# A change to a kernel

A Trainium2 kernel in raw Bass. Each change is traced through the code before it is run; then its result is given, and at the end why.

## The inputs

The reference program's inputs, by name, type and shape:

~~~text
x: float32 [4, 256, 256]
ctx_2048: float32 [4, 256, 256]
g_xattn: float32 [2]
g_ffn: float32 [2]
L0_xattn_w: float32 [256]
L0_xattn_u: float32 [256]
L0_ffn_w_gate: float32 [1024, 256]
L0_ffn_w_up: float32 [1024, 256]
L0_ffn_w_down: float32 [256, 1024]
L1_xattn_Wq: float32 [256, 256]
L1_xattn_Wk: float32 [256, 256]
L1_xattn_Wv: float32 [256, 256]
L1_ffn_gate_w: float32 [64, 256]
L1_ffn_gu_w: float32 [64, 128, 256]
L1_ffn_dp_w: float32 [64, 256, 64]
L1_ffn_sh_gate_w: float32 [64, 256]
L1_ffn_sh_up_w: float32 [64, 256]
L1_ffn_sh_down_w: float32 [256, 64]
L1_ffn_sh_gate1_w: float32 [1, 256]
~~~

## The kernel

This version passes the check below. Parts that the changes do not touch are left out, as marked.

~~~python
from contextlib import ExitStack
import numpy as np
import concourse.bass as bass
from concourse import mybir
F32 = mybir.dt.float32
F16 = mybir.dt.float16
BF16 = mybir.dt.bfloat16
ALU = mybir.AluOpType
ACT = mybir.ActivationFunctionType
AX = mybir.AxisListType
P = 128
B, S, D = 4, 256, 256
NT = B * S
TT = NT // P
HT = TT // 2
HALF = NT // 2
DK = D // P
INNER = 1024
KI = INNER // P
HEADS, HD = 32, 8
GROUPS = HEADS // 4
E, EI = 64, 64
PAIRS = E // 2 + 1
TOPK = 8
LN_EPS = 1e-5
Q_EPS = 1e-5
RMS_EPS = 1e-6
MAGIC = 12582912.0
NEG = -1e38
EXP_LN = "natural_log_exp_and_others"
ACT_SCALE = 16.0
W_SCALE = 64.0
UNSCALE = 1.0 / (ACT_SCALE * W_SCALE)
ROUTING_SCALE = 2.0 ** -6
DOWN_UNSCALE = 1.0 / (ACT_SCALE * W_SCALE * ROUTING_SCALE * W_SCALE)
def bass_flamingo(nc, x_in, ctxT_in, wkv_in, g_in, ffn_in, proj_in, gate_in, gu_in, dp_in,
                  identf_in, identh_in, routing, out):
    with ExitStack() as stack:
        def sb(name, shape, dt=F32):
            return stack.enter_context(nc.sbuf_tensor(name, shape, dt))
        def sem(name):
            return stack.enter_context(nc.semaphore(name))
        x = sb("x", [P, TT, D])
        identf = sb("identf", [P, P])
        identh = sb("identh", [P, P], F16)
        wkv = sb("wkv", [P, 2, DK])
        gates = sb("gates", [P, 4])
        tg = sb("tg", [P, 4])
        ntg = sb("ntg", [P, 4])
        magic = sb("magic", [P, 2])
        ones = sb("ones", [P, P])
        xn = sb("xn", [P, TT, D])
# ... lines 53 to 62 stand in the diff
        vaug = sb("vaug", [P, TT, HEADS, HD + 1])
        ctxT = sb("ctxT", [P, DK, NT])
        ctxH = sb("ctxH", [P, DK, NT], F16)
        ctxL = sb("ctxL", [P, DK, NT], F16)
        proj = sb("proj", [P, DK, 3 * D])
        projH = sb("projH", [P, DK, 3 * D], F16)
        projL = sb("projL", [P, DK, 3 * D], F16)
        gate = sb("gate", [P, DK, E + 1])
        gateH = sb("gateH", [P, DK, E + 1], F16)
        gateL = sb("gateL", [P, DK, E + 1], F16)
        kc = sb("kc", [P, HT, D])
        sq = sb("sq", [P, 2, D])
        ss = sb("ss", [P, HT * HEADS])
        rep = sb("rep", [P, 2, HEADS, 4, HD], F16)
        regA = sb("regA", [P, 16384])
        regB = sb("regB", [P, 9856])
        def cut(region, start, words):
            return region[:, start:start + words]
        kT = cut(regA, 0, DK * NT).rearrange("p (h t) -> p h t", h=DK)
        fst = [cut(regA, 2048, 2048), cut(regA, 4096, 2048), cut(regB, 6144, 2048)]
        CH = 2 * S
        names = ["A2", "E2", "A", "E", "NO", "EV"]
        wk = {n: cut(regA, 6144 + 1024 * i, 1024).rearrange("p (b n) -> p b n", b=2)
              for i, n in enumerate(names)}
        st = {n: cut(regA, 12288 + 1032 * i, 1028).rearrange("p (b s n) -> p b s n", b=2, s=2)
              for i, n in enumerate(["O", "Pn", "Qn"])}
        QT = cut(regA, 0, 4096).bitcast(F16).rearrange("p (g t) -> p g t", g=GROUPS)
        NE = 4
        Ex = cut(regA, 6144, NE * 1024).rearrange("p (b j n) -> p b j n", b=NE, j=2)
        NO = 3
        oT = cut(regA, 10240, NO * 2048).rearrange("p (b g n) -> p b g n", b=NO, g=GROUPS)
        sgm = cut(regA, 6144, 1024).rearrange("p (b n) -> p b n", b=2)
        inter = cut(regA, 7168, 1024).rearrange("p (b n) -> p b n", b=2)
        inH = cut(regA, 8192, 512).bitcast(F16).rearrange("p (b n) -> p b n", b=2)
        inL = cut(regA, 8704, 512).bitcast(F16).rearrange("p (b n) -> p b n", b=2)
        NR = 4
        route = cut(regA, 14336, NR * HALF).rearrange("p (b n) -> p b n", b=NR)
        accS = cut(regA, 12288, 2048).rearrange("p (h t) -> p h t", h=DK)
        LG = cut(regB, 0, 320).rearrange("p (t e) -> p t e", t=HT)
# ... lines 102 to 125 left out
        amax = sb("amax", [P, TT])
        qs = sb("qs", [P, TT])
        rqs = sb("rqs", [P, TT])
        sgs = sb("sgs", [P, TT])
        sus = sb("sus", [P, TT])
        rhs = sb("rhs", [P, TT])
        tiny = sb("tiny", [P, 8])
        so = sb("so", [P, TT])
# ... lines 134 to 138 left out
        rden = sb("rden", [P, HEADS])
# ... lines 140 to 151 left out
        v_ord = sem("v_ord")
        a_ord = sem("a_ord")
        g_ord = sem("g_ord")
        const_set = sem("const_set")
        tanh_done = sem("tanh_done")
        var_ready = sem("var_ready")
        root_ready = sem("root_ready")
        xn_ready = sem("xn_ready")
# ... lines 160 to 229 left out
        CHUNKS = [(p, 0) for p in range(NW)] + [(p, 1) for p in range(NW)]
        CHUNKS += [(p, h) for p in range(NW, PAIRS - NW) for h in range(2)]
        CHUNKS += [(p, 0) for p in range(PAIRS - NW, PAIRS)] + [(p, 1) for p in range(PAIRS - NW, PAIRS)]
        NCH = len(CHUNKS)
        LAST_USE = [max(c for c in range(NCH) if CHUNKS[c][0] == p) for p in range(PAIRS)]
        FETCH_AT = {}
        for c in range(2, NCH + 1):
# ... lines 237 to 240 left out
        FIRST_DONE = max(c for c in range(NCH) if CHUNKS[c][1] == 0)
        NORM_TILES = [(0, 4), (4, 8), (0, 4), (4, 8), (0, 4), (4, 6), (6, 8), (0, 4), (4, 8)]
# ... lines 243 to 245 left out
        def normed_rows(q):
            return sum(b - a for i, (a, b) in enumerate(NORM_TILES[:q]) if i not in FFN_NORMS)
        def halves_before(q):
            return DK * SPLIT_NORMS.index(q)
        VECTOR_ROWS = (8, 9)
        ROW_RUNS = [(0, 4), (4, 8), (8, 10), (10, 12), (12, 14), (14, 16)]
        BESIDE = {
            0: [("project", 10), ("stats", 5)], 1: [("project", 11), ("norm", 5)], 2: [("rows", 3), ("turn", 5)],
            3: [("split", 10), ("split", 11), ("project", 12)], 4: [("turn_rows", 10), ("project", 13)],
            5: [("turn_rows", 11), ("rows", 4)], 6: [("stats", 6), ("split", 12), ("split", 13)],
            7: [("norm", 6), ("turn_rows", 12)], 8: [("turn_rows", 13)], 9: [("turn", 6)], 10: [("project", 14)],
            11: [("project", 15)], 12: [("rows", 5)], 13: [("split", 14), ("split", 15)], 14: [("turn_rows", 14)],
            15: [("turn_rows", 15)], 16: [("heads_out", 0)], 17: [("heads_out", 1)],
            18: [("heads_out", 2)], 19: [("heads_out", 3)], 20: [("stats", 7)], 21: [("norm", 7)],
            22: [("turn", 7)], 23: [("logits", 0)], 24: [("weigh", 0)], 25: [("turn_weights", 0)],
# ... lines 261 to 263 left out
        BESIDE_EXPERTS = {
            0: [("heads_out", 6)], 1: [("heads_out", 7), ("stats", 8)], 2: [("norm", 8)], 3: [("turn", 8)],
            4: [("logits", 1)], 5: [("weigh", 1)], 6: [("turn_weights", 1)],
# ... lines 267 to 269 left out
        NG = B * GROUPS
        block = stack.enter_context(nc.Block())
        @block.sync
        def _(sp):
# ... lines 274 to 296 left out
            sp.wait_ge(x2_done, TT)
# ... lines 298 to 302 left out
            for c in range(NCH):
                p, h = CHUNKS[c]
                for q in range(NW + NS, PAIRS):
                    if c == FETCH_AT[q - NS] + 3:
                        load_pair(q)
                if c == NW:
                    store_routing(1)
                if c >= NR:
                    sp.wait_ge(inter_ready, c - NR + 1)
                for i in range(2):
                    row = min(2 * p + i, E)
                    sp.dma_start(route[i * EI:(i + 1) * EI, c % NR, :],
                                 routing[row:row + 1, h * HALF:(h + 1) * HALF].broadcast_to([EI, HALF])
                                 ).then_inc(ld_route[c % NR], 16)
            for h in range(2):
                sp.wait_ge(out_ready, HT * (h + 1))
                sp.dma_start(out_rows[:, HT * h:HT * (h + 1), :], x[:, HT * h:HT * (h + 1), :]).then_inc(out_done, 16)
            sp.wait_ge(out_done, 32)
        @block.gpsimd
        def _(pool):
            def clamp(m):
                pool.wait_ge(fz_ready, m + 1)
                nc.gpsimd.tensor_scalar(fst[m], fst[m], MAGIC + 1.0, MAGIC - 1.0,
                                        ALU.min, ALU.max).then_inc(fclamped, 1)
            def differences(c):
                h, s = c // 2, c % 2
                O = st["O"][:, s]
                k = kT[:, s, h * CH:(h + 1) * CH].rearrange("p (b n) -> p b n", b=2)
                view = {n: wk[n][:, s, :].rearrange("p (b n) -> p b n", b=2) for n in names}
                pool.wait_ge(scan_done, c + 1)
                nc.gpsimd.tensor_tensor(view["A2"], O[:, :, 0:S], O[:, :, 1:S + 1], ALU.subtract).then_inc(diff_done, 1)
                nc.gpsimd.tensor_tensor(view["E2"], k, O[:, :, 1:S + 1], ALU.subtract).then_inc(diff_done, 1)
                nc.gpsimd.tensor_tensor(view["A"], O[:, :, 0:S], view["NO"], ALU.subtract).then_inc(diff_done, 1)
                nc.gpsimd.tensor_tensor(view["E"], k, view["NO"], ALU.subtract).then_inc(diff_done, 1)
            def split(n):
                keys = n < TT
                pool.wait_ge(repH, n + 1)
                R = rep[:, n % 2]
# ... lines 341 to 355 stand in the diff
            def post(ins):
                done[0] += 1
# ... lines 358 to 372 stand in the diff
                                     accum_out=asum[:, m:m + 1]).then_inc(abs_done, 1)
                act.wait_ge(abs_done, m + 1)
            def to_integers(m):
                act.wait_ge(ws_ready, 1)
                nc.scalar.activation(fst[m], fst[m], ACT.Identity, bias=magic[:, 0:1],
                                     scale=rws[:, m:m + 1]).then_inc(fz_ready, 1)
            def drop_magic(m):
                act.wait_ge(fclamped, m + 1)
                nc.scalar.activation(fw[:, 2048 * m:2048 * (m + 1)], fst[m], ACT.Identity,
                                     bias=magic[:, 1:2]).then_inc(fw_ready, 1)
            def exponentials(c, which=range(4)):
                s = c % 2
                for i, (n, b) in enumerate((("A2", wkv[:, 0, s:s + 1]), ("E2", 0.0), ("A", 0.0), ("E", wkv[:, 1, s:s + 1]))):
                    if i not in which:
                        continue
                    act.wait_ge(diff_done, 4 * c + i + 1)
                    nc.scalar.activation(wk[n][:, s, :], wk[n][:, s, :], ACT.Exp, bias=b).then_inc(exp_done, 1)
            def reciprocal_guess(c):
                s = c % 2
                act.wait_ge(den_ready, c + 1)
                post(nc.scalar.activation(wk["A"][:, s, :], wk["EV"][:, s, :], ACT.Ln))
                settle()
                nc.scalar.activation(wk["A"][:, s, :], wk["A"][:, s, :], ACT.Exp, scale=-1.0).then_inc(recip_ready, 1)
            def project(n, src):
                j = n % HT
                act.wait_ge(proj_done, n + 1)
                if n >= HT:
                    act.wait_ge(repL, n - HT + 1)
                post(nc.scalar.activation(kc[:, j, :], src[:, 0:D], ACT.Copy, scale=UNSCALE))
                if n >= 2:
                    act.wait_ge(sq_read, n - 1)
                nc.scalar.activation(sq[:, n % 2, :], src[:, 0:D], ACT.Square, scale=UNSCALE).then_inc(sq_ready, 1)
                if n < TT:
                    post(nc.scalar.activation(vaug[:, n, :, 0:HD],
                                              src[:, D:2 * D].rearrange("p (h d) -> p h d", h=HEADS),
                                              ACT.Copy, scale=UNSCALE))
                settle()
                act.wait_ge(sq_ready, n + 1)
                nc.scalar.nop().then_inc(proj_read, 1)
            def split(n):
                act.wait_ge(kn_ready, n + 1)
                if n >= 2:
                    act.wait_ge(rep_turned, n - 1)
                keys = n < TT
                dst = rep[:, n % 2, :, 0:4:2, :] if keys else rep[:, n % 2, :, 0:2, :]
                src = kc[:, n % HT, :].rearrange("p (h d) -> p h d", h=HEADS).unsqueeze(2).broadcast_to([P, HEADS, 2, HD])
                nc.scalar.copy(dst, src).then_inc(repH, 1)
            def high_halves(q, b0):
                a, b = NORM_TILES[q]
                act.wait_ge(xn_turned, q + 1)
                for k in range(DK):
                    nc.scalar.copy(hH[:, k, a * P:b * P], bank(b0 + k)[:, 0:(b - a) * P]).then_inc(hH_ready, 1)
            def tokens_to_integers(h):
                for j in range(HT):
                    t = h * HT + j
                    act.wait_ge(qs_ready, h + 1)
                    nc.scalar.activation(xn[:, t, :], xn[:, t, :], ACT.Identity,
                                         bias=magic[:, 0:1], scale=rqs[:, t:t + 1]).then_inc(xz_ready, 1)
            def turned_integers(h, b0):
                act.wait_ge(xn_turned, FFN_NORMS[h] + 1)
                for k in range(DK):
                    nc.scalar.activation(xq[:, k, h * HALF:(h + 1) * HALF], bank(b0 + k), ACT.Identity,
                                         bias=magic[:, 1:2]).then_inc(xq_ready, 1)
            def ffn_silu(t):
                act.wait_ge(gate_done, t + 1)
                if t >= 1:
                    act.wait_ge(hp_done, t)
                nc.scalar.activation(fsg, bank(2, 2), ACT.Silu, scale=sgs[:, t:t + 1]).then_inc(silu_done, 1)
            def ffn_scale(t):
                act.wait_ge(hscale_ready, t + 1)
                if t >= 1:
                    act.wait_ge(hz_turned, t)
                nc.scalar.activation(fz, fhp[:, t % 2, :], ACT.Identity, bias=magic[:, 0:1],
                                     scale=rhs[:, t:t + 1]).then_inc(hz_ready, 1)
            def ffn_turned(t):
                act.wait_ge(hz_turned, t + 1)
                if t >= 2:
                    act.wait_ge(down_done, t - 1)
                nc.scalar.activation(hq[:, t % 2, :, :], bank(6, 2).rearrange("p (k t) -> p k t", k=KI), ACT.Identity,
                                     bias=magic[:, 1:2]).then_inc(hq_ready, 1)
# ... lines 453 to 460 stand in the diff
                for k in range(DK):
                    nc.scalar.copy(kT[:, k, h * HALF:(h + 1) * HALF], bank(2 * h + k)).then_inc(kT_ready, 1)
            keys_before_steps(0)
            abs_sum(0)
            keys_before_steps(1)
            exponentials(0, (0, 1))
            act.wait_ge(ld_ctx, 16)
            nc.scalar.activation(ctxH[:, :, :], ctxT[:, :, :], ACT.Copy, scale=ACT_SCALE).then_inc(splitH, 1)
            exponentials(0, (2, 3))
            abs_sum(1)
            exponentials(1)
            abs_sum(2)
            act.wait_ge(ld_proj, 32)
            nc.scalar.activation(projH[:, :, :], proj[:, :, :], ACT.Copy, scale=W_SCALE).then_inc(splitH, 1)
            nc.scalar.activation(gateH[:, :, :], gate[:, :, :], ACT.Copy, scale=W_SCALE).then_inc(splitH, 1)
            reciprocal_guess(0)
            reciprocal_guess(1)
            to_integers(0)
            to_integers(1)
            to_integers(2)
# ... lines 481 to 488 stand in the diff
            split(1)
            turned_integers(0, 2)
            drop_magic(0)
            split(2)
            split(3)
            drop_magic(1)
            reciprocal_guess(2)
            project(4, bank(0))
            project(5, bank(1))
            drop_magic(2)
            reciprocal_guess(3)
            project(6, bank(0))
            project(7, bank(1))
            nc.scalar.preload_act_table(ACT.Silu)
            ffn_silu(0)
            ffn_silu(1)
            for t in range(TT):
                ffn_scale(t)
                if t == 1:
                    tokens_to_integers(1)
# ... lines 509 to 526 stand in the diff
                    split(4)
                    split(5)
                elif t in (2, 3):
                    split(t + 4)
                elif t == 5:
                    high_halves(4, 0)
                elif t == 6:
                    project(8, bank(0))
                    project(9, bank(1))
            split(8)
            split(9)
            def probabilities(u):
                act.wait_ge(score_done, u + 1)
                if u >= NE:
                    act.wait_ge(pv_done, (u - NE) // 2 + 1)
                nc.scalar.activation(Ex[:, u % NE, :, :], bank(2 * (u % 2), 2).rearrange("p (j n) -> p j n", j=2),
                                     ACT.Exp, scale=float(HD) ** -0.5).then_inc(prob_ready, 1)
            def weights_high(p):
                act.wait_ge(ld_pair[p % NS], 32 * (p // NS + 1))
                if p >= NW:
                    act.wait_ge(edown_done, LAST_USE[p - NW] + 1)
                nc.scalar.activation(mwH[:, p % NW, :], mst[:, p % NS, :], ACT.Copy, scale=W_SCALE).then_inc(mwH_ready, 1)
# ... lines 549 to 560 stand in the diff
                    high_halves(i, b0)
                elif name == "weigh":
                    act.wait_ge(LG_ready, i + 1)
                    for j in range(HT):
                        post(nc.scalar.activation(ex[:, j, :], LG[:, j, 0:E], ACT.Exp, bias=nmx[:, j:j + 1]))
                    nc.scalar.activation(ez[:, :], LG[:, :, E], ACT.Exp, scale=-1.0).then_inc(ex_ready, 1)
                elif name == "turn_weights":
                    act.wait_ge(W_turned, i + 1)
                    if i >= 1:
                        act.wait_ge(WT_stored, 16 * i)
                    nc.scalar.activation(WT[0:E + 1, :], bank(b0)[0:E + 1, :], ACT.Copy,
                                         scale=ROUTING_SCALE).then_inc(WT_ready, 1)
            for n in range(NG):
                probabilities(2 * n)
                probabilities(2 * n + 1)
                for name, i in BESIDE.get(n, ()):
                    beside(name, i, 6)
            def experts_high(d):
                if d >= 2:
                    act.wait_ge(edown_done, d - 1)
                act.wait_ge(inter_ready, d + 1)
                nc.scalar.copy(inH[:, d % 2, :], inter[:, d % 2, :]).then_inc(inH_ready, 1)
            nc.scalar.preload_act_table(ACT.Silu)
            for c in range(NCH + 1):
                if c < NCH:
                    act.wait_ge(egu_done, c + 1)
                    if c >= 2:
                        act.wait_ge(inter_ready, c - 1)
                    nc.scalar.activation(sgm[:, c % 2, :], bank(GATE_BANK[c % 2]), ACT.Silu, scale=UNSCALE).then_inc(esilu_done, 1)
# ... lines 590 to 599 stand in the diff
                if c == FIRST_DONE + 2:
                    act.wait_ge(edown_done, FIRST_DONE + 1)
                    for k in range(DK):
                        nc.scalar.copy(accS[:, k, 0:HALF], bank(k)).then_inc(acc_read, 1)
            act.wait_ge(edown_done, NCH)
            nc.scalar.copy(accS[:, 0, HALF:NT], bank(2)).then_inc(acc_read, 1)
        @block.vector
        def _(dve):
            done = [0]
            def post(ins):
                done[0] += 1
                ins.then_inc(v_ord, 1)
            def settle():
                dve.wait_ge(v_ord, done[0])
            def link(ins):
                post(ins)
                settle()
            V = nc.vector
            begun, ended = [0], [0]
            def root_begin(src, n, mul, eps):
                e = begun[0]
                begun[0] += 1
                V.tensor_scalar(ve[:, e % 2, 0:n], src, mul, eps, ALU.mult, ALU.add).then_inc(var_ready, 1)
# ... lines 623 to 635 stand in the diff
                    post(V.bn_stats(bn[:, t, :], x[:, t, :]))
                settle()
                for t in range(a, b):
                    post(V.bn_aggr(mv[:, t, :], bn[:, t, :]))
                settle()
# ... lines 641 to 651 stand in the diff
                    else:
                        ins.then_inc(xn_ready, 1)
            def chunk(c):
                h, s = c // 2, c % 2
                two = lambda a: a.rearrange("p (b n) -> p b n", b=2)
                return (h, s, two(kT[:, s, h * CH:(h + 1) * CH]), two(ctxT[:, s, h * CH:(h + 1) * CH]),
                        {n: two(wk[n][:, s, :]) for n in names}, {n: st[n][:, s] for n in st})
            def running_max(c):
                h, s, k, v, W, Z = chunk(c)
                dve.wait_ge(kT_ready, 2 * h + s + 1)
                if c >= 2:
                    dve.wait_ge(exp_done, 4 * (c - 1))
                wb = wkv[:, 0, s:s + 1].broadcast_to([P, S])
                for b in range(2):
                    post(V.tensor_tensor_scan(Z["O"][:, b, 1:S + 1], wb, k[:, b, :], NEG, ALU.add, ALU.max))
                settle()
                V.scalar_tensor_tensor(W["NO"], k, wkv[:, 1, s:s + 1], Z["O"][:, :, 0:S], ALU.add,
                                       ALU.max).then_inc(scan_done, 1)
            def sums(c):
                h, s, k, v, W, Z = chunk(c)
                dve.wait_ge(exp_done, 4 * c + 2)
                post(V.tensor_tensor(W["EV"], W["E2"], v, ALU.mult))
                for b in range(2):
                    post(V.tensor_tensor_scan(Z["Qn"][:, b, 1:S + 1], W["A2"][:, b, :], W["E2"][:, b, :], 0.0, ALU.mult, ALU.add))
                settle()
                for b in range(2):
                    post(V.tensor_tensor_scan(Z["Pn"][:, b, 1:S + 1], W["A2"][:, b, :], W["EV"][:, b, :], 0.0, ALU.mult, ALU.add))
                settle()
                dve.wait_ge(exp_done, 4 * c + 4)
                post(V.tensor_tensor(W["EV"], W["A"], Z["Qn"][:, :, 0:S], ALU.mult))
                post(V.tensor_tensor(W["NO"], W["A"], Z["Pn"][:, :, 0:S], ALU.mult))
                post(V.tensor_tensor(W["A2"], W["E"], v, ALU.mult))
                settle()
                V.tensor_tensor(W["EV"], W["EV"], W["E"], ALU.add).then_inc(den_ready, 1)
                link(V.tensor_tensor(W["NO"], W["NO"], W["A2"], ALU.add))
            def quotient(c):
                h, s, k, v, W, Z = chunk(c)
                dve.wait_ge(recip_ready, c + 1)
                dve.wait_ge(den_ready, c + 1)
                post(V.tensor_tensor(W["EV"], W["EV"], W["A"], ALU.mult))
                post(V.tensor_tensor(W["NO"], W["NO"], W["A"], ALU.mult))
                settle()
                V.scalar_tensor_tensor(YN[:, s, h * CH:(h + 1) * CH], wk["EV"][:, s, :], -2.0, wk["NO"][:, s, :],
                                       ALU.add, ALU.mult).then_inc(y_ready, 1)
            def weight_scales():
                dve.wait_ge(abs_summed, 1)
                link(V.tensor_scalar(ws[:, 0:3], bank(7)[:, 0:3], 1.0 / (INNER * D), Q_EPS, ALU.mult, ALU.add))
                post(V.tensor_scalar(wdt[:, :], ws[:, 2:3], tg[:, 1:2], None, ALU.mult))
                V.reciprocal(rws[:, 0:3], ws[:, 0:3]).then_inc(ws_ready, 1)
            def project(n):
                j = n % HT
                dve.wait_ge(sq_ready, n + 1)
                V.tensor_reduce(ss[:, j * HEADS:(j + 1) * HEADS], sq[:, n % 2, :].rearrange("p (h d) -> p h d", h=HEADS),
                                AX.X, ALU.add).then_inc(sq_read, 1)
            def rows_begin(r):
                a, b = ROW_RUNS[r]
                dve.wait_ge(sq_read, b)
# ... lines 709 to 719 stand in the diff
            def split(n):
                dve.wait_ge(repH, n + 1)
                rows = kc[:, n % HT, :].rearrange("p (h d) -> p h d", h=HEADS).unsqueeze(2).broadcast_to([P, HEADS, 2, HD])
                V.tensor_tensor(rep[:, n % 2, :, 2:4, :], rows, rep[:, n % 2, :, 0:2, :], ALU.subtract).then_inc(repL, 1)
            def turn_rows(n, src):
                dve.wait_ge(rep_turned, n + 1)
                dst = KT if n < TT else QT
                t = n % TT
                V.tensor_copy(dst[:, :, t * P:(t + 1) * P],
                              src.bitcast(F16).rearrange("p (g t) -> p g t", g=GROUPS)).then_inc(qk_ready, 1)
            def low_halves(q, b0):
                a, b = NORM_TILES[q]
                for k in range(DK):
                    dve.wait_ge(hH_ready, halves_before(q) + k + 1)
                    V.tensor_tensor(hL[:, k, a * P:b * P], bank(b0 + k)[:, 0:(b - a) * P], hH[:, k, a * P:b * P],
                                    ALU.subtract).then_inc(hL_ready, 1)
            def add_y(h):
                for j in range(HT):
                    t = h * HT + j
                    dve.wait_ge(y_turned, (t | 1) + 1)
                    V.scalar_tensor_tensor(x[:, t, :], bank(j // 2)[:, (j % 2) * D:(j % 2 + 1) * D], ntg[:, 0:1],
                                           x[:, t, :], ALU.mult, ALU.add).then_inc(x1_done, 1)
                dve.wait_ge(x1_done, HT * (h + 1))
            def token_scales(h):
                settle()
                hs = slice(h * HT, (h + 1) * HT)
                link(V.tensor_reduce(amax[:, hs], xn[:, hs, :], AX.X, ALU.max, apply_absolute_value=True))
                link(V.tensor_scalar(qs[:, hs], amax[:, hs], 1.0 / 127.0, Q_EPS, ALU.mult, ALU.add))
                post(V.tensor_scalar(sus[:, hs], qs[:, hs], ws[:, 1:2], None, ALU.mult))
                post(V.tensor_scalar(sgs[:, hs], qs[:, hs], ws[:, 0:1], None, ALU.mult))
                V.reciprocal(rqs[:, hs], qs[:, hs]).then_inc(qs_ready, 1)
                settle()
            def ffn_inner(t):
                dve.wait_ge(silu_done, t + 1)
                dve.wait_ge(up_done, t + 1)
                if t >= 2:
                    dve.wait_ge(hz_ready, t - 1)
                V.scalar_tensor_tensor(fhp[:, t % 2, :], bank(4, 2), sus[:, t:t + 1], fsg, ALU.mult, ALU.mult).then_inc(hp_done, 1)
                dve.wait_ge(hp_done, t + 1)
                link(V.tensor_reduce(tiny[:, 0:1], fhp[:, t % 2, :], AX.X, ALU.max, apply_absolute_value=True))
                link(V.tensor_scalar(tiny[:, 1:2], tiny[:, 0:1], 1.0 / 127.0, Q_EPS, ALU.mult, ALU.add))
                V.reciprocal(rhs[:, t:t + 1], tiny[:, 1:2]).then_inc(hscale_ready, 1)
                post(V.tensor_tensor(so[:, t:t + 1], tiny[:, 1:2], wdt[:, :], ALU.mult))
                settle()
            def ffn_residual(t):
                dve.wait_ge(down_done, t + 1)
                V.scalar_tensor_tensor(x[:, t, :], bank(6)[:, 0:D], so[:, t:t + 1], x[:, t, :],
                                       ALU.mult, ALU.add).then_inc(x2_done, 1)
            post(V.memset(magic[:, 0:1], MAGIC))
            post(V.memset(magic[:, 1:2], -MAGIC))
            post(V.memset(ones[:, :], 1.0))
            post(V.memset(vaug[:, :, :, HD:HD + 1], 1.0))
            post(V.memset(st["O"][:, :, :, 0:1], NEG))
            post(V.memset(st["Pn"][:, :, :, 0:1], 0.0))
            post(V.memset(st["Qn"][:, :, :, 0:1], 0.0))
            settle()
            V.memset(tiny[:, :], 0.0).then_inc(const_set, 1)
            dve.wait_ge(ld_x[0], 16)
            stats(0)
            dve.wait_ge(ld_x[1], 16)
            stats(1)
            norm(0, 1.0)
            norm(1, 1.0)
            dve.wait_ge(tanh_done, 1)
            post(V.tensor_scalar(ntg[:, :], tg[:, :], -1.0, None, ALU.mult))
            post(V.tensor_scalar(tgd[:, :], tg[:, 3:4], DOWN_UNSCALE, None, ALU.mult))
# ... lines 786 to 788 left out
            def low_part(i, lo, hi, src, scale):
                dve.wait_ge(splitH, i + 1)
                V.scalar_tensor_tensor(lo[:, :, :], src[:, :, :], scale, hi[:, :, :], ALU.mult,
# ... lines 792 to 804 left out
            stats(2)
# ... lines 806 to 808 left out
            norm(2, 1.0)
# ... lines 810 to 826 left out
            stats(3)
            for t in range(1, TT):
                ffn_inner(t)
                ffn_residual(t - 1)
                if t == 1:
                    rows_end(1)
                    norm(3, 1.0)
                    token_scales(1)
                elif t == 3:
                    turn_rows(4, bank(0))
                    turn_rows(5, bank(1))
                elif t == 4:
                    turn_rows(6, bank(0))
                    dve.wait_ge(x2_done, HT)
                    stats(4)
                elif t == 5:
                    turn_rows(7, bank(1))
                    norm(4, ACT_SCALE)
                elif t == 6:
# ... lines 846 to 850 left out
            split(8)
            split(9)
            turn_rows(8, bank(0))
            ffn_residual(TT - 1)
            turn_rows(9, bank(1))
            dve.wait_ge(x2_done, TT)
            def heads_out(t, b0):
                dve.wait_ge(o_turned, t + 1)
                o = bank(b0, 2).rearrange("p (h e) -> p h e", e=32)
                link(V.reciprocal(rden[:, :].unsqueeze(2), o[:, :, HD:HD + 1]))
                link(V.tensor_tensor(oat.rearrange("p (h d) -> p h d", h=HEADS), o[:, :, 0:HD],
                                     rden[:, :].unsqueeze(2).broadcast_to([P, HEADS, HD]), ALU.mult))
                V.scalar_tensor_tensor(x[:, t, :], oat, tg[:, 2:3], x[:, t, :], ALU.mult, ALU.add).then_inc(x3_done, 1)
                dve.wait_ge(x3_done, t + 1)
            def logits(h, src):
                dve.wait_ge(logit_done, h + 1)
                link(V.tensor_scalar(LG[:, :, 0:E + 1], src.rearrange("p (t e) -> p t e", t=HT)[:, :, 0:E + 1], UNSCALE,
                                     None, ALU.mult))
                for j in range(HT):
                    post(V.max(mx[:, j, :], LG[:, j, 0:E]))
                settle()
                V.tensor_scalar(nmx[:, :], mx[:, :, 0], -1.0, None, ALU.mult).then_inc(LG_ready, 1)
                for j in range(HT):
                    post(V.match_replace(zap[:, j, :], mx[:, j, :], LG[:, j, 0:E], 2.0 * NEG))
                settle()
            def weigh(h):
# ... lines 877 to 879 left out
                for j in range(HT):
                    post(V.scalar_tensor_tensor(Wf[:, j, 0:E], zap[:, j, :], NEG, ex[:, j, :], ALU.is_lt, ALU.mult,
                                                accum_out=esum[:, j:j + 1]))
                link(V.tensor_scalar(ez[:, :], ez[:, :], 1.0, None, ALU.add))
                link(V.reciprocal(esum[:, :], esum[:, :]))
                post(V.reciprocal(Wf[:, :, E], ez[:, :]))
                V.tensor_tensor(Wf[:, :, 0:E], Wf[:, :, 0:E], esum[:, :].unsqueeze(2).broadcast_to([P, HT, E]),
                                ALU.mult).then_inc(W_ready, 1)
                settle()
            def weights_low(p):
                dve.wait_ge(mwH_ready, p + 1)
                V.scalar_tensor_tensor(mwL[:, p % NW, :], mst[:, p % NS, :], W_SCALE, mwH[:, p % NW, :],
                                       ALU.mult, ALU.subtract).then_inc(mwL_ready, 1)
            def beside(name, i, b0):
                if name == "project":
                    project(i)
                elif name == "rows":
                    rows_begin(i)
                    rows_end(i)
                elif name == "turn_rows":
                    turn_rows(i, bank(7))
                elif name == "stats":
                    stats(i)
                elif name == "norm":
                    norm(i, ACT_SCALE)
                elif name == "turn":
                    low_halves(i, b0)
                elif name == "heads_out":
                    heads_out(i, b0)
                elif name == "logits":
                    logits(i, bank(b0))
                elif name == "weigh":
                    weigh(i)
                elif name == "weights":
# ... lines 914 to 920 left out
            for n in range(NG + 1):
                if n >= 1:
                    heads_sum(n - 1)
                for name, i in BESIDE.get(n, ()):
                    beside(name, i, 6)
            def experts_residual(h):
                for t in range(HT * h, HT * (h + 1)):
                    dve.wait_ge(acc_turned, (t | 1) + 1)
                    V.scalar_tensor_tensor(x[:, t, :], bank(OUT_BANK[t // 2])[:, (t % 2) * D:(t % 2 + 1) * D], tgd[:, 0:1],
                                           x[:, t, :], ALU.mult, ALU.add).then_inc(out_ready, 1)
            for c in range(NCH + 1):
                d = c - 1
                if c < NCH:
                    dve.wait_ge(esilu_done, c + 1)
                    V.tensor_tensor(sgm[:, c % 2, :], bank(GATE_BANK[c % 2] + 1), sgm[:, c % 2, :], ALU.mult).then_inc(et_done, 1)
# ... lines 936 to 940 left out
                if c < NCH:
                    dve.wait_ge(et_done, c + 1)
                    dve.wait_ge(ld_route[c % NR], 32 * (c // NR + 1))
                    V.tensor_tensor(inter[:, c % 2, :], route[:, c % NR, :], sgm[:, c % 2, :], ALU.mult).then_inc(inter_ready, 1)
                for name, i in BESIDE_EXPERTS.get(c, ()):
# ... lines 946 to 950 left out
            dve.wait_ge(edown_done, NCH)
# ... lines 952 to 954 left out
        def _(pe):
            T = nc.tensor
            def turn_norm(q, b0):
                a, b = NORM_TILES[q]
                for t in range(a, b):
# ... lines 960 to 963 left out
                    for k in range(DK):
                        mm = T.transpose(bank(b0 + k)[:, (t - a) * P:(t - a + 1) * P], xn[:, t, k * P:(k + 1) * P], identf[:, :])
# ... lines 966 to 973 left out
            def project(n, dst):
                keys = n < TT
                t = n % TT
# ... lines 977 to 1054 left out
            pe.wait_ge(proj_read, TT)
# ... lines 1056 to 1059 left out
            for t in range(TT):
                if t + 1 < TT:
# ... lines 1062 to 1064 left out
                if t + 2 < TT:
# ... lines 1066 to 1071 left out
                elif t == 2:
                    turn_rows(4, bank(0))
                    turn_rows(5, bank(1))
                elif t in (3, 4):
# ... lines 1076 to 1080 left out
                if t == 5:
                    pe.wait_ge(qk_ready, TT)
                    turn_norm(4, 0)
                elif t == 6:
                    project(8, bank(0))
                    project(9, bank(1))
            narrow(TT - 1)
# ... lines 1088 to 1090 left out
            reader = {6: (x2_done, TT), 7: (hq_ready, TT), 2: (prob_ready, 2 * NG), 3: (prob_ready, 2 * NG)}
# ... lines 1092 to 1094 left out
            def beside(name, i, b0):
# ... lines 1096 to 1098 left out
                elif name == "turn_rows":
                    take(7, (qk_ready, i + 1))
                    turn_rows(i, bank(7))
                elif name == "turn":
# ... lines 1103 to 1105 left out
                elif name == "heads_out":
# ... lines 1107 to 1113 left out
                elif name == "logits":
# ... lines 1115 to 1126 left out
                elif name == "turn_weights":
# ... lines 1128 to 1155 left out
            for n in range(NG + 1):
                if n % GROUPS == 0 and n < NG:
                    pe.wait_ge(qk_ready, TT + 2 * (n // GROUPS + 1))
                if n < NG:
# ... lines 1160 to 1163 left out
                for name, i in BESIDE.get(n, ()):
                    beside(name, i, 6)
            def experts_in(c):
# ... lines 1167 to 1174 left out
                elif c == 1:
                    pe.wait_ge(oT_ready, NG)
# ... lines 1177 to 1201 left out
            for c in range(NCH + 2):
                if c < NCH:
# ... lines 1204 to 1206 left out
                for name, i in BESIDE_EXPERTS.get(c, ()):
# ... lines 1208 to 1212 left out
def kernel(x, ctx_2048, g_xattn, g_ffn, L0_xattn_w, L0_xattn_u, L0_ffn_w_gate, L0_ffn_w_up, L0_ffn_w_down,
# ... lines 1214 to 1218 left out
    def rows(a):
# ... lines 1220 to 1224 left out
    ffn = np.stack([rows(A(w).T).reshape(P, -1) for w in (L0_ffn_w_gate, L0_ffn_w_up, L0_ffn_w_down)], 1)
    kv = np.concatenate([A(L1_xattn_Wk), A(L1_xattn_Wv)], 0)
    proj = np.concatenate([rows(A(L1_xattn_Wq).T), rows(kv[0::2].T), rows(kv[1::2].T)], 2)
    gate = rows(np.concatenate([A(L1_ffn_gate_w), A(L1_ffn_sh_gate1_w)], 0).T)
# ... lines 1229 to 1235 left out
    arrays = {
        "x": x.reshape(NT, D),
        "ctxT": rows(A(ctx_2048).reshape(NT, D).T),
# ... lines 1239 to 1256 left out
~~~

## The check

Each version is built for the chip and then run in the instruction-level simulator with its race detector on. The run must end, and the outputs must be finite and agree with the reference within bounds. A version can fail by a data race, a semaphore race, a deadlock, NaN or inf, wrong values, a read of memory that it has not written, or a refusal by the build. The simulator fills memory that was never written with NaN and refuses most reads of bytes that still belong to an earlier tile.

## Change 1, to the kernel above

~~~diff
--- before.py
+++ after.py
@@ -53,10 +53,11 @@
         bn = sb("bn", [P, TT, 6])
         mv = sb("mv", [P, TT, 2])
         ve = sb("ve", [P, 2, P])
-        lnv = sb("lnv", [P, P])
+        mhalf = sb("mhalf", [P, P])
+        guess = sb("guess", [P, P])
         root = sb("root", [P, 2, P])
         newt = sb("newt", [P, P])
-        rstd = sb("rstd", [P, P])
+        rstd = sb("rstd", [P, 2, P])
         hH = sb("hH", [P, DK, NT], F16)
         hL = sb("hL", [P, DK, NT], F16)
         KT = sb("KT", [P, GROUPS, NT], F16)
@@ -341,15 +342,53 @@
                 rows = kc[:, n % HT, :].rearrange("p (h d) -> p h d", h=HEADS).unsqueeze(2).broadcast_to([P, HEADS, 2, HD])
                 hi, lo = (R[:, :, 0:4:2, :], R[:, :, 1:4:2, :]) if keys else (R[:, :, 0:2, :], R[:, :, 2:4, :])
                 nc.gpsimd.tensor_tensor(lo, rows, hi, ALU.subtract).then_inc(repL, 1)
+            def beside_roots(tasks):
+                for name, i in tasks:
+                    if name == "stats":
+                        inverse_root(NORM_TILES[i][1] - NORM_TILES[i][0])
+                    elif name == "rows":
+                        inverse_root((ROW_RUNS[i][1] - ROW_RUNS[i][0]) * HEADS)
+                    elif name == "split" and i not in VECTOR_ROWS:
+                        split(i)
+            done = [0]
+            def link(ins):
+                done[0] += 1
+                ins.then_inc(g_ord, 1)
+                pool.wait_ge(g_ord, done[0])
+            event = [0]
+            def inverse_root(n):
+                e = event[0]
+                event[0] += 1
+                pool.wait_ge(var_ready, e + 1)
+                v, y, t = ve[:, e % 2, 0:n], guess[:, 0:n], newt[:, 0:n]
+                link(nc.gpsimd.tensor_tensor(y, v, mhalf[:, 0:n], ALU.pow))
+                link(nc.gpsimd.tensor_tensor(t, v, y, ALU.mult))
+                link(nc.gpsimd.tensor_tensor(t, t, y, ALU.mult))
+                link(nc.gpsimd.tensor_scalar(t, t, -0.5, 1.5, ALU.mult, ALU.add))
+                nc.gpsimd.tensor_tensor(root[:, e % 2, 0:n], t, y, ALU.mult).then_inc(root_ready, 1)
+                pool.wait_ge(root_ready, e + 1)
+            link(nc.gpsimd.memset(mhalf[:, :], -0.5))
+            inverse_root(HT)
+            inverse_root(HT)
             for c in range(4):
                 differences(c)
+            inverse_root(HT)
+            inverse_root(HT * HEADS)
             clamp(0)
             clamp(1)
-            for n in range(2 * TT):
-                if n == HT:
-                    clamp(2)
-                if n not in VECTOR_ROWS:
-                    split(n)
+            for n in range(HT):
+                split(n)
+            clamp(2)
+            inverse_root(HT * HEADS)
+            inverse_root(HT)
+            for n in range(HT, TT):
+                split(n)
+            inverse_root(HT)
+            inverse_root(2 * HEADS)
+            for n in range(NG + 1):
+                beside_roots(BESIDE.get(n, ()))
+            for c in range(NCH + 1):
+                beside_roots(BESIDE_EXPERTS.get(c, ()))
         @block.scalar
         def _(act):
             done = [0]
@@ -358,15 +397,6 @@
                 ins.then_inc(a_ord, 1)
             def settle():
                 act.wait_ge(a_ord, done[0])
-            event = [0]
-            def first_root(n):
-                e = event[0]
-                event[0] += 1
-                act.wait_ge(var_ready, e + 1)
-                post(nc.scalar.activation(lnv[:, 0:n], ve[:, e % 2, 0:n], ACT.Ln))
-                settle()
-                nc.scalar.activation(root[:, e % 2, 0:n], lnv[:, 0:n], ACT.Exp, scale=-0.5).then_inc(root_ready, 1)
-                act.wait_ge(root_ready, e + 1)
             def abs_sum(m):
                 act.wait_ge(ld_ffn[m], 16)
                 nc.scalar.activation(cut(regB, 0, 2048), fst[m], ACT.Abs,
@@ -453,8 +483,6 @@
             act.wait_ge(ld_const, 64)
             nc.scalar.activation(tg[:, :], gates[:, :], ACT.Tanh).then_inc(tanh_done, 1)
             nc.scalar.preload_act_table_set(EXP_LN)
-            first_root(HT)
-            first_root(HT)
             act.wait_ge(const_set, 1)
             def keys_before_steps(h):
                 act.wait_ge(xn_turned, h + 1)
@@ -481,8 +509,6 @@
             for n in range(HT):
                 project(n, bank(4 + n % 2))
             exponentials(2)
-            first_root(HT)
-            first_root(HT * HEADS)
             exponentials(3)
             tokens_to_integers(0)
             split(0)
@@ -509,18 +535,7 @@
                     turned_integers(1, 0)
                 elif t == TT - 2:
                     nc.scalar.preload_act_table_set(EXP_LN)
-                elif t == TT - 1:
-                    first_root(2 * HEADS)
                 ffn_turned(t)
-                if t == 0:
-                    nc.scalar.preload_act_table_set(EXP_LN)
-                    first_root(HT * HEADS)
-                    first_root(HT)
-                    nc.scalar.preload_act_table(ACT.Silu)
-                elif t == 4:
-                    nc.scalar.preload_act_table_set(EXP_LN)
-                    first_root(HT)
-                    nc.scalar.preload_act_table(ACT.Silu)
                 if t + 2 < TT:
                     ffn_silu(t + 2)
                 if t == 1:
@@ -549,12 +564,8 @@
             def beside(name, i, b0):
                 if name == "project":
                     project(i, bank(6))
-                elif name == "rows":
-                    first_root((ROW_RUNS[i][1] - ROW_RUNS[i][0]) * HEADS)
                 elif name == "split":
                     split(i)
-                elif name == "norm":
-                    first_root(NORM_TILES[i][1] - NORM_TILES[i][0])
                 elif name == "weights":
                     weights_high(i)
                 elif name == "turn":
@@ -590,10 +601,10 @@
                 if c >= 1:
                     experts_high(c - 1)
                 for name, i in BESIDE_EXPERTS.get(c, ()):
-                    if name in ("norm", "weigh"):
+                    if name == "weigh":
                         nc.scalar.preload_act_table_set(EXP_LN)
                     beside(name, i, 2)
-                    if name in ("norm", "weigh"):
+                    if name == "weigh":
                         nc.scalar.preload_act_table(ACT.Silu)
                 if c in FETCHED:
                     weights_high(FETCHED[c])
@@ -623,13 +634,9 @@
             def root_end(n, gain):
                 e = ended[0]
                 ended[0] += 1
-                v, r = ve[:, e % 2, 0:n], root[:, e % 2, 0:n]
-                dve.wait_ge(var_ready, e + 1)
                 dve.wait_ge(root_ready, e + 1)
-                link(V.tensor_tensor(newt[:, 0:n], v, r, ALU.mult))
-                link(V.tensor_tensor(newt[:, 0:n], newt[:, 0:n], r, ALU.mult))
-                link(V.tensor_scalar(newt[:, 0:n], newt[:, 0:n], -0.5 * gain, 1.5 * gain, ALU.mult, ALU.add))
-                link(V.tensor_tensor(rstd[:, 0:n], newt[:, 0:n], r, ALU.mult))
+                link(V.tensor_scalar(rstd[:, e % 2, 0:n], root[:, e % 2, 0:n], gain, None, ALU.mult))
+                return rstd[:, e % 2, :]
             def stats(q):
                 a, b = NORM_TILES[q]
                 for t in range(a, b):
@@ -641,11 +648,11 @@
                 root_begin(mv[:, a:b, 1], b - a, 1.0, LN_EPS)
             def norm(q, gain):
                 a, b = NORM_TILES[q]
-                root_end(b - a, gain)
+                scale = root_end(b - a, gain)
                 if q in FORMER:
                     dve.wait_ge(xn_turned, FORMER[q] + 1)
                 for t in range(a, b):
-                    ins = V.tensor_scalar(xn[:, t, :], x[:, t, :], mv[:, t, 0:1], rstd[:, t - a:t - a + 1],
+                    ins = V.tensor_scalar(xn[:, t, :], x[:, t, :], mv[:, t, 0:1], scale[:, t - a:t - a + 1],
                                           ALU.subtract, ALU.mult)
                     if q in FFN_NORMS:
                         post(ins)
@@ -709,11 +716,11 @@
                 root_begin(ss[:, (a % HT) * HEADS:(a % HT + b - a) * HEADS], (b - a) * HEADS, 1.0 / HD, RMS_EPS)
             def rows_end(r):
                 a, b = ROW_RUNS[r]
-                root_end((b - a) * HEADS, 1.0)
+                scale = root_end((b - a) * HEADS, 1.0)
                 dve.wait_ge(proj_read, b)
                 for n in range(a, b):
                     rows = kc[:, n % HT, :].rearrange("p (h d) -> p h d", h=HEADS)
-                    root = rstd[:, (n - a) * HEADS:(n - a + 1) * HEADS]
+                    root = scale[:, (n - a) * HEADS:(n - a + 1) * HEADS]
                     V.tensor_tensor(rows, rows, root.unsqueeze(2).broadcast_to([P, HEADS, HD]),
                                     ALU.mult).then_inc(kn_ready, 1)
                 dve.wait_ge(kn_ready, b)
~~~

### Trace

1. Hunks in order.
   - Buffers: `lnv` becomes `mhalf` and `guess` (each [P,128] F32), and `rstd` becomes [P,2,128].
   - Pool: gains `beside_roots`, `link` on `g_ord`, `inverse_root` (reads `ve`, `mhalf`; writes `guess`, `newt`, `root`; waits `var_ready`, increments `root_ready`), a memset, and a new call order around `differences`, `clamp`, `split`.
   - Scalar: loses `first_root`, its calls, two preload pairs in the ffn loop, and the preloads around "norm" in the experts loop.
   - Vector: `root_end` shrinks to one scaling of `root` into `rstd[:, e % 2]`. `norm` and `rows_end` use the returned slice.

2. Sizes. NT=1024, TT=8, HT=4, so HT*HEADS=128, which fits the 128 columns of `ve`, `guess`, `newt`, `root`. SBUF grows by 512 B (two buffers for one) plus 512 B (`rstd`), 1 KiB in all. The printed buffers add up to about 201.8 thousand bytes of about 208 KiB, but lines 102-125 and 134-151 are left out. The total cannot be formed, so a small doubt stays.

3. Operands. `tensor_tensor(y, v, mhalf[:, 0:n], ALU.pow)` has two fp32 SBUF inputs and an SBUF output; no PSUM is touched, as GpSimd requires. The Trainium skill does not say which engines accept `pow`. Its description of elementwise work on the Q7 cores as software gives no reason against it, but legality is not proved. `tensor_scalar` on Pool is already used by `clamp`. On Vector, `tensor_scalar(..., gain, None, ALU.mult)` has the same form as the `ntg` line.

4. First reads. `mhalf` is filled over all 128 columns by `link(nc.gpsimd.memset(mhalf[:, :], -0.5))` before the first `inverse_root`. `guess` and `newt` are written at 0:n before they are read at 0:n. `root` at 0:n is written before `root_ready`. No name `lnv` remains in the printed code.

5. Arithmetic. y = v^-0.5, then t = v·y, t·y, 1.5 - 0.5·t, then t·y: one Newton step, as before. The old code put the gain into the constants; now Vector multiplies at the end. Gain 1.0 or 16 gives the same value. v is a variance plus eps, hence positive, so no NaN arises.

6. Pool to Pool order. The skill warns that program order on Pool does not order the cores. Each step ends with `pool.wait_ge(g_ord, done[0])`: memset gives 1, event 0 gives 2 to 5, event 1 gives 6 to 9. The last step has `pool.wait_ge(root_ready, e + 1)`. So `guess` and `newt` are free when the next event writes them. `root_ready` now has the single producer Pool.

7. Event sequence. Vector begins, so far as printed: `stats(0)`, `stats(1)`, then `stats(2)`, rows 0, rows 1, `stats(3)`, `stats(4)`, rows 2. The row begins are on lines left out, but the removed Scalar calls had sizes HT, HT, HT, 128, 128, HT, HT, 64. Pool calls HT, HT; HT, 128; 128, HT; HT, 64. They are the same sizes in the same order. In BESIDE, Vector begins at "stats" and Pool now keys on "stats": stats 5 (n=0), rows 3 (2), rows 4 (5), stats 6 (6), rows 5 (12), stats 7 (20), then stats 8 at c=1. `NORM_TILES` has nine entries, so 5 to 8 finish the list. Old Scalar keyed on "norm", with no rows event between a stats and its norm (5: n=0,1; 6: n=6,7), so the numbering agrees.

8. Slot reuse. Does Pool write `root[e % 2]` while Vector still reads event e-2? Pool waits `var_ready >= e+1`, which `root_begin(e)` raises. At most two events are open: 0,1 begin, then `norm(0)`, `norm(1)` end them before event 2. `root_end` finishes its read with `link`. For `ve[e % 2]`, Vector passed `root_ready >= e-1` before `root_begin(e)`, and Pool's reads were finished by then.

9. `rstd`. The four linked operations that used to precede the overwrite are gone, so could `norm(0)` still be reading it? Event 1 writes slot 1. Event 2 writes slot 0 only after the `link` of event 1, issued behind `norm(0)`'s readers on a strict FIFO engine, has settled. The second slot covers this.

10. Pool blocking, early part. `differences(3)` waits `scan_done >= 4`, and `running_max(3)` waits `exp_done >= 8`. Scalar issues exponentials 0 and 1 early. Pool cannot serve event 2 until then. If `running_max(3)` stood behind `norm(2)` on Vector, Pool and Vector would block each other. Its line is among 792-804 or 810-826, left out. `norm(2)` needs tiles after `add_y(0)`, hence `quotient(0)` and `quotient(1)`, after which the s=0 and s=1 work buffers are free for chunks 2 and 3. An early position is plausible but unproved.

11. Pool blocking, clamps. `clamp(0)` now sits behind events 2 and 3. Event 3 needs `sq_read >= 4`, from Vector's `project` 0-3, behind Scalar projects 0-3. Scalar reaches `drop_magic(0)`, the wait on `fclamped`, only after these and after `split(1)`. Events 2 and 3 need nothing that follows `drop_magic(0)`. Scalar `split(2)` needs `rep_turned >= 1`, hence Pool `split(0)`, which comes after the clamps; `fz_ready` was raised long before. No cycle is seen.

12. Middle part. `clamp(2)` follows split 3 as before, and `drop_magic(2)` waits for 3. Events 4 and 5 need projects 4-7 and `add_y(1)`, which lie past that point on Scalar but need no further Pool work. Vector's `rows_end(1)` at t=1 then supplies `kn_ready` for splits 4-7. Scalar issues these at t=1,2,3. Vector's `stats(4)` comes at t=4, and Pool takes its event only after split 7. Event 7 follows, and rows 8 and 9 belong to Vector.

13. BESIDE on Pool. At n=3, splits 10 and 11 wait for `repH` 11 and 12, behind rows 3 at n=2. At n=6, Vector begins stats 6 before splits 12 and 13 matter, and Pool takes them in that order. Rows 5 (n=12) precedes splits 14 and 15 (n=13). This matches Scalar's order.

14. Waits lost by Scalar. Its `var_ready` waits ordered it behind Vector, and `root_ready` ordered Vector behind Scalar. Scalar's write of `Ex` over `wk` comes after `tokens_to_integers(1)`, which waits `qs_ready` 2, past `quotient(3)`. Vector's `QT` over `fst[0]` goes through `rep_turned`, whose chain includes Scalar's `repH` behind `drop_magic(0)`. Some other overlaps rest on layouts left out.

15. Tables. Exp in "weigh" keeps its preload pair. The ffn loop keeps Silu until the EXP_LN preload at t=6, after the last `ffn_silu(7)` at t=5. Norms issue no Scalar instruction of their own now.

16. Weighing. No fault is established. The riskiest access is Pool's write of `root[:, e % 2]`, closed by `pool.wait_ge(var_ready, e + 1)` behind Vector's linked `root_end`. Remaining doubts are the `pow` operand, the unseen place of `running_max(3)`, and SBUF space. The forecast is a pass.

Verdict before the run: it passes the check (chance of passing: 80 in 100).

### Result

The version passed the check. It also gave the right result on a Trainium2 chip.

## Why change 1 passed

A near version failed with a data race:

~~~text
RaceCondition: Single-core race (core 0)
WRITE(rstd) without proper synchronization with prior op READ(rstd) which is DVE instruction #28, but this WRITE is only synchronized with DVE instructions through #27.
Prior Instruction I-1724 : DVE TensorScalarPtr wait:S[v_ord]>=24 out=[dt.float32@xn_set:[[2048, 128], [1, 256]]] in=[dt.float32@x_set:[[2048, 128], [1, 256]], dt.float32@mv_set:[[16, 128], [1, 1]], dt.float32@rstd_set:[[128, 128], [1, 1]]] op0=AluOpType.subtract reverse0=False op1=AluOpType.mult reverse1=False apply_transpose=False is_tensor_scalar_addr=False is_scalar_tensor_tensor=False is_tensor_tensor_scan=False negate_second_output=False  update:S[xn_ready]++1
[cut]
~~~

From that version to this one:

~~~diff
--- before.py
+++ after.py
@@ -58,5 +58,5 @@
         root = sb("root", [P, 2, P])
         newt = sb("newt", [P, P])
-        rstd = sb("rstd", [P, P])
+        rstd = sb("rstd", [P, 2, P])
         hH = sb("hH", [P, DK, NT], F16)
         hL = sb("hL", [P, DK, NT], F16)
@@ -636,5 +636,6 @@
                 ended[0] += 1
                 dve.wait_ge(root_ready, e + 1)
-                link(V.tensor_scalar(rstd[:, 0:n], root[:, e % 2, 0:n], gain, None, ALU.mult))
+                link(V.tensor_scalar(rstd[:, e % 2, 0:n], root[:, e % 2, 0:n], gain, None, ALU.mult))
+                return rstd[:, e % 2, :]
             def stats(q):
                 a, b = NORM_TILES[q]
@@ -648,9 +649,9 @@
             def norm(q, gain):
                 a, b = NORM_TILES[q]
-                root_end(b - a, gain)
+                scale = root_end(b - a, gain)
                 if q in FORMER:
                     dve.wait_ge(xn_turned, FORMER[q] + 1)
                 for t in range(a, b):
-                    ins = V.tensor_scalar(xn[:, t, :], x[:, t, :], mv[:, t, 0:1], rstd[:, t - a:t - a + 1],
+                    ins = V.tensor_scalar(xn[:, t, :], x[:, t, :], mv[:, t, 0:1], scale[:, t - a:t - a + 1],
                                           ALU.subtract, ALU.mult)
                     if q in FFN_NORMS:
@@ -716,9 +717,9 @@
             def rows_end(r):
                 a, b = ROW_RUNS[r]
-                root_end((b - a) * HEADS, 1.0)
+                scale = root_end((b - a) * HEADS, 1.0)
                 dve.wait_ge(proj_read, b)
                 for n in range(a, b):
                     rows = kc[:, n % HT, :].rearrange("p (h d) -> p h d", h=HEADS)
-                    root = rstd[:, (n - a) * HEADS:(n - a + 1) * HEADS]
+                    root = scale[:, (n - a) * HEADS:(n - a + 1) * HEADS]
                     V.tensor_tensor(rows, rows, root.unsqueeze(2).broadcast_to([P, HEADS, HD]),
                                     ALU.mult).then_inc(kn_ready, 1)
~~~

The weakest place is Vector's overwrite of `rstd`. The old `root_end` issued three linked `newt` operations before writing `rstd`. The first `settle()` already stood behind the earlier norm's readers, so one buffer sufficed. The change removes them, and the scaling multiply comes first.

The near version kept one `rstd`. By count, the eight memsets, two `stats` calls of nine instructions each and `norm(0)`'s multiply are DVE instructions 1 to 27. Number 28 is the first `xn` subtraction, whose `wait:S[v_ord]>=24` fits 7 + 8 + 8 + 1 posts. It increments only `xn_ready`, on which Vector does not wait here. The blamed write is likely `norm(1)`'s `link(V.tensor_scalar(rstd[:, 0:n], ...))`, covered through #27 only.

Here `rstd[:, e % 2, 0:n]` sends event 1 to the other slot. Its `link` settles behind `norm(0)`'s readers before event 2 returns to slot 0. `return rstd[:, e % 2, :]` makes `norm` and `rows_end` read the matching slot.

The deciding rule fits the message: on Vector, a reuse must be covered by a wait or an explicit drain reaching past the last reader, even when that reader is on Vector itself. The PSUM page states strict FIFO for the Vector queue; the Vector page states a drain between operations and warns about read-after-write. Neither settles this write-after-read. The near version on a chip: not run.

The trace in hindsight. The forecast was right. Step 9 decided it: it names the lost linked operations and closes the reuse with event 1's `link` and the second slot. Its count is false: three linked operations preceded the overwrite of `rstd`, and the fourth was the overwrite itself.

Step 2 is false: "about 201.8 thousand bytes". The printed buffers sum to 202,200; 201,816 omits the 384 bytes of the small late tiles.

Step 12 is false in part: projects 4-7 "lie past that point on Scalar". `project(4)` and `project(5)` precede `drop_magic(2)`; only 6 and 7 follow it.

Step 16 ranks the `root` write as riskiest, where the near run shows it was `rstd`.

Steps 7, 10, 11 and 14 rest partly on left-out lines, and step 3 on a guess about `pow`. The result settles the `pow` operand, the SBUF space and the place of `running_max(3)`.

To carry over. When linked operations are removed ahead of a write to a reused scratch buffer, check whether a wait between the buffer's last reader and the next write still covers that reader, or whether a second slot with a linked write in between does.
